# Warm-up matmuls before the first tensor-engine work, and self-attention rotation and head masking split into separate key and query steps across the vector and scalar engines

A Trainium2 kernel in raw Bass, reviewed for correctness before it was run.

## The reference

~~~python
import numpy as np
import jax
import jax.numpy as jnp
def _softmax(x, axis=-1):
    return jax.nn.softmax(x, axis=axis)
def _gelu(x):
    return jax.nn.gelu(x, approximate=True)
def _silu(x):
    return jax.nn.silu(x)
def _sigmoid(x):
    return jax.nn.sigmoid(x)
def _layernorm(x, axis=-1, eps=1e-05):
    m = jnp.mean(x, axis=axis, keepdims=True)
    v = jnp.var(x, axis=axis, keepdims=True)
    return (x - m) / jnp.sqrt(v + eps)
def _scatter_add(tgt, idx, src, axis=0):
    return tgt.at[idx].add(src)
def _segment_sum(src, seg, n):
    return jax.ops.segment_sum(src, seg, n)
kernel_name = 'mk_decoder_preln_d1_seqx_r8_e9571b'
def setup_inputs(seed: int=0):
    np.random.seed(seed)
    _w = jnp.asarray
    def _rec_inputs():
        import jax
        import jax.numpy as jnp
        _rk = jax.random.key(seed)
        x = -0.0003929 + 0.9999 * jax.random.normal(jax.random.fold_in(_rk, 1), (16, 64, 128), jnp.float32)
        _lenS = 64 - jax.random.randint(jax.random.fold_in(_rk, 7), (16,), 0, max(1, 64 // 4) + 1, jnp.int32)
        _lenS2 = 64 - jax.random.randint(jax.random.fold_in(_rk, 8), (16,), 0, max(1, 64 // 4) + 1, jnp.int32)
        _ctx_768P = jax.random.normal(jax.random.fold_in(_rk, 11), (16, 16, 96), jnp.float32)
        _ctx_768c = jax.random.dirichlet(jax.random.fold_in(_rk, 511), 0.3 * jnp.ones((16,), jnp.float32), (16, 64))
        _ctx_768t = jnp.einsum('bsk,bkd->bsd', _ctx_768c, _ctx_768P)
        _ctx_768t = _ctx_768t * jax.lax.rsqrt(jnp.mean(jnp.square(_ctx_768t)) + 1e-12) * 0.953939
        ctx_768 = 2.09791e-05 + 1.00001 * (_ctx_768t + 0.3 * jax.random.normal(jax.random.fold_in(_rk, 611), (16, 64, 96), jnp.float32))
        return (x, ctx_768)
    x, ctx_768 = _rec_inputs()
    def _L0_attn_setup():
        import jax, jax.numpy as jnp
        import numpy as np
        HIDDEN = 128
        HEADS = 16
        HEAD_DIM = HIDDEN // HEADS
        ROPE_BASE = 10000.0
        def _rope_cos_sin(seq_len, dim):
            inv_freq = 1.0 / ROPE_BASE ** (jnp.arange(0, dim, 2, dtype=jnp.float32) / dim)
            t = jnp.arange(seq_len, dtype=jnp.float32)
            freqs = jnp.einsum('i,j->ij', t, inv_freq)
            emb = jnp.concatenate([freqs, freqs], axis=-1)
            return (jnp.cos(emb), jnp.sin(emb))
        def _apply_rope(x, cos, sin):
            x1, x2 = (x[..., 0::2], x[..., 1::2])
            c = cos[..., :x1.shape[-1]]
            s = sin[..., :x1.shape[-1]]
            return jnp.concatenate([x1 * c - x2 * s, x1 * s + x2 * c], axis=-1)
        key = jax.random.key(seed)
        ks = jax.random.split(key, 9)
        B, S = (4, 256)
        lim = 1.0 / np.sqrt(HIDDEN)
        def lin(kw, kb):
            W = jax.random.uniform(kw, (HIDDEN, HIDDEN), jnp.float32, -lim, lim)
            b = jax.random.uniform(kb, (HIDDEN,), jnp.float32, -lim, lim)
            return (W, b)
        Wq, bq = lin(ks[0], ks[1])
        Wk, bk = lin(ks[2], ks[3])
        Wv, bv = lin(ks[4], ks[5])
        Wo, bo = lin(ks[6], ks[7])
        x = jax.random.normal(ks[8], (B, S, HIDDEN), jnp.float32)
        return {'x': x, 'Wq': Wq, 'bq': bq, 'Wk': Wk, 'bk': bk, 'Wv': Wv, 'bv': bv, 'Wo': Wo, 'bo': bo}
    _L0_attn_all = _L0_attn_setup()
    _L0_attn_in = {k: v for k, v in _L0_attn_all.items() if k in ('Wq', 'bq', 'Wk', 'bk', 'Wv', 'bv', 'Wo', 'bo')}
    del _L0_attn_all
    def _L0_xattn_setup():
        import jax, jax.numpy as jnp
        import numpy as np
        HEADS = 8
        DIM_HEAD = 64
        QUERY_DIM = 128
        CONTEXT_DIM = 96
        INNER = HEADS * DIM_HEAD
        key = jax.random.key(seed)
        ks = jax.random.split(key, 7)
        B, Sq, Skv = (4, 512, 128)
        x = jax.random.normal(ks[0], (B, Sq, QUERY_DIM), dtype=jnp.float32)
        context = jax.random.normal(ks[1], (B, Skv, CONTEXT_DIM), dtype=jnp.float32)
        Wq = jax.random.normal(ks[2], (QUERY_DIM, INNER), dtype=jnp.float32) * QUERY_DIM ** (-0.5)
        Wk = jax.random.normal(ks[3], (CONTEXT_DIM, INNER), dtype=jnp.float32) * CONTEXT_DIM ** (-0.5)
        Wv = jax.random.normal(ks[4], (CONTEXT_DIM, INNER), dtype=jnp.float32) * CONTEXT_DIM ** (-0.5)
        Wo = jax.random.normal(ks[5], (INNER, QUERY_DIM), dtype=jnp.float32) * INNER ** (-0.5)
        bo = jax.random.normal(ks[6], (QUERY_DIM,), dtype=jnp.float32) * 0.01
        return {'x': x, 'context': context, 'Wq': Wq, 'Wk': Wk, 'Wv': Wv, 'Wo': Wo, 'bo': bo}
    _L0_xattn_all = _L0_xattn_setup()
    _L0_xattn_in = {k: v for k, v in _L0_xattn_all.items() if k in ('Wq', 'Wk', 'Wv', 'Wo', 'bo')}
    del _L0_xattn_all
    def _L0_ffn_setup():
        import jax, jax.numpy as jnp
        import numpy as np
        B, L, D = (4, 256, 128)
        E, K, S = (8, 2, 2)
        F = 176
        SCALE = 1.0
        INIT = 0.02
        def _swiglu(x, wg, wu, wd):
            return jax.nn.silu(x @ wg) * (x @ wu) @ wd
        key = jax.random.key(seed)
        ks = jax.random.split(key, 8)
        return {'hidden_states': jax.random.normal(ks[0], (B, L, D), jnp.float32), 'gate_w': jax.random.normal(ks[1], (D, E), jnp.float32) * INIT, 'exp_gate': jax.random.normal(ks[2], (E, D, F), jnp.float32) * INIT, 'exp_up': jax.random.normal(ks[3], (E, D, F), jnp.float32) * INIT, 'exp_down': jax.random.normal(ks[4], (E, F, D), jnp.float32) * INIT, 'sh_gate': jax.random.normal(ks[5], (S, D, F), jnp.float32) * INIT, 'sh_up': jax.random.normal(ks[6], (S, D, F), jnp.float32) * INIT, 'sh_down': jax.random.normal(ks[7], (S, F, D), jnp.float32) * INIT}
    _L0_ffn_all = _L0_ffn_setup()
    _L0_ffn_in = {k: v for k, v in _L0_ffn_all.items() if k in ('gate_w', 'exp_gate', 'exp_up', 'exp_down', 'sh_gate', 'sh_up', 'sh_down')}
    del _L0_ffn_all
    return {'x': x, 'ctx_768': ctx_768, 'L0_attn_Wq': _L0_attn_in['Wq'], 'L0_attn_bq': _L0_attn_in['bq'], 'L0_attn_Wk': _L0_attn_in['Wk'], 'L0_attn_bk': _L0_attn_in['bk'], 'L0_attn_Wv': _L0_attn_in['Wv'], 'L0_attn_bv': _L0_attn_in['bv'], 'L0_attn_Wo': _L0_attn_in['Wo'], 'L0_attn_bo': _L0_attn_in['bo'], 'L0_xattn_Wq': _L0_xattn_in['Wq'], 'L0_xattn_Wk': _L0_xattn_in['Wk'], 'L0_xattn_Wv': _L0_xattn_in['Wv'], 'L0_xattn_Wo': _L0_xattn_in['Wo'], 'L0_xattn_bo': _L0_xattn_in['bo'], 'L0_ffn_gate_w': _L0_ffn_in['gate_w'], 'L0_ffn_exp_gate': _L0_ffn_in['exp_gate'], 'L0_ffn_exp_up': _L0_ffn_in['exp_up'], 'L0_ffn_exp_down': _L0_ffn_in['exp_down'], 'L0_ffn_sh_gate': _L0_ffn_in['sh_gate'], 'L0_ffn_sh_up': _L0_ffn_in['sh_up'], 'L0_ffn_sh_down': _L0_ffn_in['sh_down']}
def reference(x, ctx_768, L0_attn_Wq, L0_attn_bq, L0_attn_Wk, L0_attn_bk, L0_attn_Wv, L0_attn_bv, L0_attn_Wo, L0_attn_bo, L0_xattn_Wq, L0_xattn_Wk, L0_xattn_Wv, L0_xattn_Wo, L0_xattn_bo, L0_ffn_gate_w, L0_ffn_exp_gate, L0_ffn_exp_up, L0_ffn_exp_down, L0_ffn_sh_gate, L0_ffn_sh_up, L0_ffn_sh_down):
    import jax
    import jax.numpy as jnp
    def _L0_attn_ref(x, Wq, bq, Wk, bk, Wv, bv, Wo, bo):
        import jax, jax.numpy as jnp
        import numpy as np
        HIDDEN = 128
        HEADS = 16
        HEAD_DIM = HIDDEN // HEADS
        ROPE_BASE = 10000.0
        def _rope_cos_sin(seq_len, dim):
            inv_freq = 1.0 / ROPE_BASE ** (jnp.arange(0, dim, 2, dtype=jnp.float32) / dim)
            t = jnp.arange(seq_len, dtype=jnp.float32)
            freqs = jnp.einsum('i,j->ij', t, inv_freq)
            emb = jnp.concatenate([freqs, freqs], axis=-1)
            return (jnp.cos(emb), jnp.sin(emb))
        def _apply_rope(x, cos, sin):
            x1, x2 = (x[..., 0::2], x[..., 1::2])
            c = cos[..., :x1.shape[-1]]
            s = sin[..., :x1.shape[-1]]
            return jnp.concatenate([x1 * c - x2 * s, x1 * s + x2 * c], axis=-1)
        B, S, _ = x.shape
        scale = HEAD_DIM ** (-0.5)
        def proj(W, b):
            y = jnp.einsum('bsd,ed->bse', x, W) + b
            return y.reshape(B, S, HEADS, HEAD_DIM).transpose(0, 2, 1, 3)
        q = proj(Wq, bq)
        k = proj(Wk, bk)
        v = proj(Wv, bv)
        cos, sin = _rope_cos_sin(S, HEAD_DIM)
        cos = cos[None, None]
        sin = sin[None, None]
        q = _apply_rope(q, cos, sin) * scale
        k = _apply_rope(k, cos, sin)
        attn = jnp.einsum('bhsd,bhtd->bhst', q, k)
        attn = jax.nn.softmax(attn, axis=-1)
        out = jnp.einsum('bhst,bhtd->bhsd', attn, v)
        out = out.transpose(0, 2, 1, 3).reshape(B, S, HIDDEN)
        return jnp.einsum('bsd,ed->bse', out, Wo) + bo
    def _L0_xattn_ref(x, context, Wq, Wk, Wv, Wo, bo):
        import jax, jax.numpy as jnp
        import numpy as np
        HEADS = 8
        DIM_HEAD = 64
        QUERY_DIM = 128
        CONTEXT_DIM = 96
        INNER = HEADS * DIM_HEAD
        B, Sq, _ = x.shape
        h, d = (HEADS, DIM_HEAD)
        scale = d ** (-0.5)
        q = (x @ Wq).reshape(B, Sq, h, d).transpose(0, 2, 1, 3)
        k = (context @ Wk).reshape(B, -1, h, d).transpose(0, 2, 1, 3)
        v = (context @ Wv).reshape(B, -1, h, d).transpose(0, 2, 1, 3)
        scores = jnp.einsum('bhid,bhjd->bhij', q, k) * scale
        attn = jax.nn.softmax(scores, axis=-1)
        out = jnp.einsum('bhij,bhjd->bhid', attn, v)
        out = out.transpose(0, 2, 1, 3).reshape(B, Sq, h * d)
        return out @ Wo + bo
    def _L0_ffn_ref(hidden_states, gate_w, exp_gate, exp_up, exp_down, sh_gate, sh_up, sh_down):
        import jax, jax.numpy as jnp
        import numpy as np
        B, L, D = (4, 256, 128)
        E, K, S = (8, 2, 2)
        F = 176
        SCALE = 1.0
        INIT = 0.02
        def _swiglu(x, wg, wu, wd):
            return jax.nn.silu(x @ wg) * (x @ wu) @ wd
        Bx, Lx, Dx = hidden_states.shape
        x = hidden_states.reshape(-1, Dx)
        T = x.shape[0]
        shared = jnp.zeros_like(x)
        for i in range(sh_gate.shape[0]):
            shared = shared + _swiglu(x, sh_gate[i], sh_up[i], sh_down[i])
        logits = x @ gate_w
        probs = jax.nn.softmax(logits.astype(jnp.float32), axis=-1)
        w, sel = jax.lax.top_k(probs, K)
        w = w / jnp.sum(w, axis=-1, keepdims=True)
        w = w.astype(hidden_states.dtype)
        Wte = jnp.zeros((T, exp_gate.shape[0]), hidden_states.dtype)
        Wte = Wte.at[jnp.arange(T)[:, None], sel].add(w)
        routed = jnp.zeros_like(x)
        for e in range(exp_gate.shape[0]):
            routed = routed + Wte[:, e:e + 1] * _swiglu(x, exp_gate[e], exp_up[e], exp_down[e])
        out = shared + SCALE * routed
        return out.reshape(Bx, Lx, Dx)
    x = x + _L0_attn_ref(_layernorm(x, axis=-1), L0_attn_Wq, L0_attn_bq, L0_attn_Wk, L0_attn_bk, L0_attn_Wv, L0_attn_bv, L0_attn_Wo, L0_attn_bo)
    x = x + _L0_xattn_ref(_layernorm(x, axis=-1), ctx_768, L0_xattn_Wq, L0_xattn_Wk, L0_xattn_Wv, L0_xattn_Wo, L0_xattn_bo)
    x = x + _L0_ffn_ref(_layernorm(x, axis=-1), L0_ffn_gate_w, L0_ffn_exp_gate, L0_ffn_exp_up, L0_ffn_exp_down, L0_ffn_sh_gate, L0_ffn_sh_up, L0_ffn_sh_down)
    return x
_drawn_inputs = setup_inputs
def setup_inputs(seed=0):
    import zlib
    import numpy as np
    out = dict(_drawn_inputs(seed))
    spreads = {}
    factors = {'L0_attn_Wq': 4.032,
     'L0_attn_bq': 8.0,
     'L0_attn_Wk': 3.958,
     'L0_attn_bk': 8.0,
     'L0_xattn_bo': 6.099,
     'L0_ffn_gate_w': 8.0,
     'L0_ffn_exp_gate': 8.0,
     'L0_ffn_exp_up': 8.0,
     'L0_ffn_exp_down': 8.0,
     'L0_ffn_sh_gate': 6.754,
     'L0_ffn_sh_up': 6.695,
     'L0_ffn_sh_down': 6.7}
    for name, (base, spread) in spreads.items():
        noise = np.random.default_rng([zlib.crc32(name.encode()), seed]).standard_normal(out[name].shape)
        drawn = base * np.exp(spread * noise) if base else spread * noise
        out[name] = jnp.asarray(drawn.astype(out[name].dtype))
    for name, factor in factors.items():
        out[name] = (out[name] * factor).astype(out[name].dtype)
    return out
~~~

## The kernel before

This version passed the check below.

Parts that the change does not touch are left out, as marked.

~~~python
from contextlib import ExitStack
import numpy as np
import concourse.bass as bass
from concourse import mybir
P = 128
B, S, D = 16, 64, 128
T = B * S
NT = T // P
HALF = T // 2
TPH = NT // 2
BPH = B // 2
H1, D1 = 16, 8
G, HG = 4, 4
H2, D2 = 8, 64
HP = H2 // 2
DC = 96
E, F, NSH = 8, 176, 2
FT = (E + NSH) * F
KT = -(-FT // P)
RT = E * F // P
assert RT * P == E * F
EPS = 1e-5
SCALE1, SCALE2 = D1 ** -0.5, D2 ** -0.5
NU1, NU = 16, 24
BLK = 8
WLO = 32
ORDER = list(range(RT, KT)) + list(range(RT)) + list(range(RT)) + list(range(RT, KT))
MISC = (["ln1_0", "q_0", "k_0", "ln1_1", "q_1", "k_1", "v_0", "cv_0", "cv_1", "q_2", "k_2", "v_1",
         "q_3", "k_3", "cv_2", "cv_3", "wo_0", "ln2_0", "kx_4"]
        + [f"xq_0_{i}" for i in range(HP)] + ["kx_5", "kx_6", "wo_1", "kx_7", "cv_4", "ln2_1"]
        + [f"xq_1_{i}" for i in range(HP)] + ["cv_5", "xwo_0", "cv_6", "xwo_1", "cv_7", "xwo_2"]
        + [f"xwo_{p}" for p in range(3, 6)] + ["ln3_0", "xwo_6", "gate_0", "xwo_7"]
        + ["wt_0", "ln3_1", "gate_1", "wt_1"])
LN = ["ln1_0", "ln1_1", "ln2_0", "ln2_1", "ln3_0", "ln3_1"]
def decoder_layer(nc, x, ctxT, attn_w, attn_b, bias_rows, xw_q, xw_k, xw_v, xw_o, gate_w, w_gate, w_up,
                  w_down, consts, rope, selector, out):
    f32, f16, i32 = mybir.dt.float32, mybir.dt.float16, mybir.dt.int32
    ALU, ACT, AX = mybir.AluOpType, mybir.ActivationFunctionType, mybir.AxisListType
    ctx = ExitStack()
    with ctx:
        def sb(name, shape, dt=f32):
            return ctx.enter_context(nc.sbuf_tensor(name, shape, dt))
        def sem(name):
            return ctx.enter_context(nc.semaphore(name))
# ... lines 45 to 49 left out
        xn_sb = sb("xn_sb", [P, 2, TPH, D])
        xnT = sb("xnT", [D, 2, T], f16)
        ctxT_sb = sb("ctxT_sb", [P, T])
        attn_w_sb = sb("attn_w_sb", [D, 2, 5, D], f16)
        wo_sb = sb("wo_sb", [D, D])
        attn_b_sb = sb("attn_b_sb", [D, 5])
        rows_sb = sb("rows_sb", [P, 2, D])
        xwq_sb = sb("xwq_sb", [D, 2, H2 * D2], f16)
        CH = H2 * D2
        xwk_sb = sb("xwk_sb", [P, CH])
# ... lines 60 to 62 left out
        gate_raw = sb("gate_raw", [D, E])
        gate_sb = sb("gate_sb", [D, 2, E], f16)
        wg_sb = sb("wg_sb", [D, 2, FT], f16)
        wu_sb = sb("wu_sb", [D, 2, FT], f16)
        wd_sb = sb("wd_sb", [P, 2, KT * D], f16)
        consts_sb = sb("consts_sb", [P, D + HG + 2 + G + E * E + 2 * 32])
        ident = consts_sb[:, 0:D]
        mask_h4 = consts_sb[:, D:D + HG]
# ... lines 71 to 76 left out
        QT = 4 * S
        t12 = sb("t12", [D, 2 * HALF])
        OT = t12
# ... lines 80 to 83 left out
        VM = sb("VM", [P, 2, NT, G, 2, 32])
# ... lines 85 to 88 left out
        NE = 4
# ... lines 90 to 94 left out
        NPT = 6
        PT = sb("PT", [P, NPT, BLK * S])
        PTx = sb("PTx", [P, 2, BLK, 2, S])
        OTx = t12[:, 0:2 * HP * P].rearrange("p (r k s) -> p r k s", r=2, k=HP)
        st = sb("st", [P, TPH, 6])
        mv = sb("mv", [P, 2, TPH, 2])
# ... lines 101 to 104 left out
        lm = sb("lm", [P, TPH])
        gt, eq = (qkr[:, i * TPH * E * E:(i + 1) * TPH * E * E].rearrange("p (n e f) -> p n e f", n=TPH, e=E)
                  for i in range(2))
        rank = sb("rank", [P, TPH, E])
# ... lines 109 to 113 left out
        wte = sb("wte", [P, TPH, E])
        wT = sb("wT", [P, T], f16)
        ffn = qG[:, :, :].rearrange("p g t -> p (g t)").rearrange("p (n t) -> p n t", t=HALF)
        sg, hu, hh = ffn[:, 0:2, :], ffn[:, 2:4, :], ffn[:, 4:6, :]
        hs = ffn[:, 6:8, :].bitcast(f16).rearrange("p r (i t) -> p r i t", i=2)
        raw = qG[:, :, :].rearrange("p g t -> p (g t)")
        attn_raw, xwq_raw = raw[:, 0:5 * D], raw[:, 5 * D:5 * D + CH]
        y_sb = x2_sb
        bank = [ctx.enter_context(nc.psum_tensor(f"bank{i}", [P, 512], f32)) for i in range(8)]
        sbank = lambda u: bank[u % 3]
        tbank = lambda u: bank[3 + u % 2]
        kxbank = lambda i: bank[min(3 + i, 5)]
        pvb = bank[5]
        gbank = lambda u: bank[u % 2]
        ubank = lambda u: bank[2 + u % 2]
        wbank = bank[4]
        ld = {n: sem(f"ld_{n}") for n in ("x0", "x1", "ctx", "aw", "wo", "ab", "rows", "xq", "xk", "xv", "xo", "gw",
                                          "cst", "rope", "sel")}
        chunk_in = [sem(f"chunk_in{i}") for i in range(2)]
        chunk_hi = sem("chunk_hi")
        chunk_lo = sem("chunk_lo")
        aw_hi, aw_lo = sem("aw_hi"), sem("aw_lo")
        padded = sem("padded")
        zeroed = sem("zeroed")
        dve_c = sem("dve_c")
        pool_c = sem("pool_c")
        act_c = sem("act_c")
        misc_full = [sem(f"misc_full{i}") for i in range(2)]
        misc_free = [sem(f"misc_free{i}") for i in range(2)]
        gw_split = sem("gw_split")
        kx_full, kx_free = sem("kx_full"), sem("kx_free")
        xn_ready = sem("xn_ready")
        var_ready = sem("var_ready")
        rstd_ready = sem("rstd_ready")
        xnT_hi = sem("xnT_hi")
        rot_ready = sem("rot_ready")
        q0_masked = sem("q0_masked")
        q_masked = sem("q_masked")
        k_masked = sem("k_masked")
        vm_ready = sem("vm_ready")
        s_full = sem("s_full")
        s_sub = sem("s_sub")
        e_ready = sem("e_ready")
        r_ready = sem("r_ready")
        p_ready = sem("p_ready")
        t_full = sem("t_full")
        t_copied = sem("t_copied")
        pv_full = sem("pv_full")
# ... lines 162 to 177 left out
        def misc(name):
            i = MISC.index(name)
            return i % 2, i // 2
        def misc_claim(pe, name):
            b, n = misc(name)
            if n:
                pe.wait_ge(misc_free[b], n)
            return bank[6 + b], misc_full[b]
        def misc_read(eng, name):
            b, n = misc(name)
# ... lines 188 to 193 left out
        CHUNKS = []
# ... lines 195 to 200 left out
        CHUNK_AT = [3, 4, 7, 8, 10, 11, 12, 13, 16, 17, 18, 20, 21]
# ... lines 202 to 208 left out
        def _(sp):
            def load(name, dst, src):
                sp.dma_start(dst, src).then_inc(ld[name], 16)
            def load_x(hf):
                sp.dma_start(x_sb[:, hf * TPH:(hf + 1) * TPH, :],
                             x[hf * HALF:(hf + 1) * HALF].rearrange("(n p) d -> p n d", p=P)).then_inc(ld[f"x{hf}"], 16)
            load_x(0)
            load("xk", xwk_sb[0:DC, :], xw_k)
# ... lines 217 to 225 left out
            load("sel", sel_sb[:], selector)
            for c, (src, _, r, cols) in enumerate(CHUNKS):
                if c >= 2:
                    sp.wait_ge(chunk_lo, c - 1)
                dst = stage[c % 2][0:r, 0:cols.stop - cols.start]
                if len(src.shape) == 3:
                    dst = dst.rearrange("p (k d) -> p k d", d=D)
                sp.dma_start(dst, src).then_inc(chunk_in[c % 2], 16)
            for hf in range(2):
                sp.wait_ge(y_ready, hf + 1)
                sp.dma_start(out[hf * HALF:(hf + 1) * HALF].rearrange("(n p) d -> p n d", p=P),
                             y_sb[:, hf * TPH:(hf + 1) * TPH, :]).then_inc(stored, 16)
            sp.wait_ge(stored, 32)
        @block.gpsimd
        def _(pool):
            def rest(dst, src, k):
                pool.wait_ge(aw_hi, k)
                nc.gpsimd.tensor_tensor(dst[1], src, dst[0], ALU.subtract).then_inc(aw_lo, 1)
            def inverse_std(k):
                pool.wait_ge(var_ready, k + 1)
                if k >= 2:
                    pool.wait_ge(xn_ready, k - 1)
                nc.gpsimd.tensor_scalar(ve[:, k % 2, :], mv[:, k % 2, :, 1], EPS, None, ALU.add).then_inc(pool_c, 1)
                pool.wait_ge(pool_c, k + 2)
                nc.gpsimd.tensor_tensor(rstd[:, k % 2, :], ve[:, k % 2, :], minus_half[:],
                                        ALU.pow).then_inc(rstd_ready, 1)
            def mask_q(quad):
                pool.wait_ge(rot_ready, quad + 1)
                nc.gpsimd.tensor_tensor(qG[:, :, quad * QT:(quad + 1) * QT],
                                        qr[:, quad % 2, :].unsqueeze(1).broadcast_to([D, G, QT]),
                                        mask_g.unsqueeze(2).broadcast_to([D, G, QT]), ALU.mult).then_inc(q_masked, 1)
            def mask_k(quad):
                pool.wait_ge(rot_ready, quad + 1)
                nc.gpsimd.tensor_tensor(
                    kM[:, 4 * quad:4 * quad + 4],
                    kr[:, quad % 2, :].rearrange("p (b t) -> p b t", t=S).unsqueeze(2).broadcast_to([D, 4, HG, S]),
                    mask_h4.unsqueeze(1).unsqueeze(3).broadcast_to([D, 4, HG, S]), ALU.mult).then_inc(k_masked, 1)
            def split_chunk(c):
                _, dst, r, cols = CHUNKS[c]
                pool.wait_ge(chunk_hi, c + 1)
                nc.gpsimd.tensor_tensor(dst[0:r, 1, cols], stage[c % 2][0:r, 0:cols.stop - cols.start],
                                        dst[0:r, 0, cols], ALU.subtract).then_inc(chunk_lo, 1)
            def split_h(u):
                r = rows(ORDER[u])
                pool.wait_ge(h_hi, u + 1)
                nc.gpsimd.tensor_tensor(hs[0:r, u % 2, 1, :], hh[0:r, u % 2, :], hs[0:r, u % 2, 0, :],
                                        ALU.subtract).then_inc(h_lo, 1)
            def divide(u):
                pool.wait_ge(r_ready, u - NU1 + 1)
                v = ex[:, u % NE, :].rearrange("p (c t) -> p c t", t=S)
                nc.gpsimd.tensor_tensor(v, v, rs[:, u % NE, :].unsqueeze(2).broadcast_to([P, BLK, S]),
                                        ALU.mult).then_inc(p_ready, 1)
            def x2_bias(hf):
                b, n = misc(f"wo_{hf}")
                pool.wait_ge(misc_free[b], n + 1)
                tl = slice(hf * TPH, (hf + 1) * TPH)
                nc.gpsimd.tensor_tensor(x2b_sb[:, tl, :], x2_sb[:, tl, :],
                                        rows_sb[:, 1:2, :].broadcast_to([P, TPH, D]), ALU.add).then_inc(xb_ready, 1)
            nc.gpsimd.memset(minus_half[:], -0.5).then_inc(pool_c, 1)
            pool.wait_ge(pool_c, 1)
            inverse_std(0)
            rest([attn_w_sb[:, i].rearrange("p k d -> p (k d)") for i in range(2)], attn_raw, 1)
            inverse_std(1)
            rest([xwq_sb[:, i] for i in range(2)], xwq_raw, 2)
            nc.gpsimd.memset(VM[:], 0.0).then_inc(zeroed, 1)
            nc.gpsimd.memset(wT[:], 0.0).then_inc(zeroed, 1)
            pool.wait_ge(ld["rows"], 16)
            pool.wait_ge(xn_ready, 2)
            nc.gpsimd.tensor_tensor(xb_sb[:], x_sb[:], rows_sb[:, 0:1, :].broadcast_to([P, NT, D]),
                                    ALU.add).then_inc(xb_ready, 1)
            nc.gpsimd.memset(PTx[:], 0.0).then_inc(zeroed, 1)
            mask_q(1)
            mask_q(2)
            mask_k(2)
            for c in range(3):
                split_chunk(c)
            mask_q(3)
            mask_k(3)
            for c in range(3, 8):
                split_chunk(c)
# ... lines 306 to 326 left out
        def _(act):
            def copy_kx(i):
                hp, hf = i % HP, i // HP
                if hf == 0:
                    act.wait_ge(kx_full, i + 1)
                    ps, free = kxbank(i), kx_free
                else:
                    ps, free = misc_read(act, f"kx_{i}")
                if i == 0:
                    act.wait_ge(ld["cst"], 16)
                src = ps[:, :].rearrange("p (b t) -> p b t", t=S)
                for j in range(2):
                    ins = nc.scalar.activation(kxM[:, hp, hf * BPH:(hf + 1) * BPH, j, :], src, ACT.Copy,
                                               scale=mask_h2[:, j:j + 1])
                ins.then_inc(free, 1)
            def split_weights(dst, src, name):
                act.wait_ge(ld[name], 16)
                nc.scalar.copy(dst, src).then_inc(aw_hi, 1)
            def chunk_float16(c):
                _, dst, r, cols = CHUNKS[c]
                landed(act, c)
                nc.scalar.copy(dst[0:r, 0, cols], stage[c % 2][0:r, 0:cols.stop - cols.start]).then_inc(chunk_hi, 1)
            def copy_xnT(stage, hf):
                ps, _ = misc_read(act, f"ln{stage}_{hf}")
                nc.scalar.copy(xnT[:, 0, hf * HALF:(hf + 1) * HALF], ps[:, :]).then_inc(xnT_hi, 1)
            def copy_v(hf):
                if hf == 0:
                    act.wait_ge(zeroed, 1)
                ps, free = misc_read(act, f"v_{hf}")
                for b2 in range(2):
                    for h2 in range(2):
                        src = ps[b2 * S:(b2 + 1) * S, :].rearrange("p (n a h d) -> p n a h d", a=2, h=2, d=D1)[:, :, :, h2, :]
                        dst = VM[h2 * S:(h2 + 1) * S, b2, hf * TPH:(hf + 1) * TPH].rearrange(
                            "p n g a c -> p (n g) a c")
                        for a in range(2):
                            col = (2 * a + h2) * D1
                            ins = nc.scalar.copy(dst[:, :, a, col:col + D1], src[:, :, a, :])
                ins.then_inc(free, 1)
            def mask_q0():
                act.wait_ge(rot_ready, 1)
                act.wait_ge(aw_lo, 2)
                for g in range(G):
                    nc.scalar.activation(qG[:, g, 0:QT], qr[:, 0, :], ACT.Copy,
                                         scale=mask_g[:, g:g + 1]).then_inc(q0_masked, 1)
            def exponentials(u):
                act.wait_ge(s_sub, u + 1)
                if u >= NE:
                    act.wait_ge(t_full, u - NE + 1)
                nc.scalar.activation(ex[:, u % NE, :], sh[:, u % 2, :], ACT.Exp,
                                     scale=SCALE1 if u < NU1 else SCALE2).then_inc(e_ready, 1)
            def copy_t(u):
                act.wait_ge(t_full, u + 1)
                if u < NU1:
                    if u >= NPT:
                        act.wait_ge(pv_full, (u - NPT) // 4 + 1)
                    nc.scalar.copy(PT[:, u % NPT, :], tbank(u)[:, :]).then_inc(t_copied, 1)
                else:
                    if u == NU1:
                        act.wait_ge(zeroed, 3)
# ... lines 386 to 399 left out
            def bias_ot(quad):
                act.wait_ge(pv_copied, quad + 1)
                o = OT[:, quad * QT:(quad + 1) * QT]
                nc.scalar.activation(o, o, ACT.Identity, bias=attn_b_sb[:, 4:5]).then_inc(ot_ready, 1)
            def copy_xq(hf):
                act.wait_ge(s_full, NU1 if hf else NU1 // 2)
                for hp in range(HP):
                    ps, free = misc_read(act, f"xq_{hf}_{hp}")
                    nc.scalar.copy(qx[:, hp, hf * HALF:(hf + 1) * HALF], ps[:, :]).then_inc(free, 1)
            def copy_otx(p):
                act.wait_ge(pv_full, 4 + p + 1)
# ... lines 411 to 425 left out
            def h_float16(u):
                r = rows(ORDER[u])
                act.wait_ge(h_ready, u + 1)
                if u >= 2:
                    act.wait_ge(down_done, u - 1)
                nc.scalar.copy(hs[0:r, u % 2, 0, :], hh[0:r, u % 2, :]).then_inc(h_hi, 1)
            act.dma_start(ctxT_sb[0:DC, :], ctxT).then_inc(ld["ctx"], 16)
            act.dma_start(consts_sb[:], consts).then_inc(ld["cst"], 16)
            act.dma_start(attn_b_sb[:], attn_b).then_inc(ld["ab"], 16)
            split_weights(attn_w_sb[:, 0].rearrange("p k d -> p (k d)"), attn_raw, "aw")
            copy_xnT(1, 0)
            split_weights(xwq_sb[:, 0], xwq_raw, "xq")
            copy_kx(0)
            copy_kx(1)
            copy_xnT(1, 1)
            mask_q0()
            copy_kx(2)
            for j in range(NU + 4):
                if j == 16:
                    copy_t(14)
                    copy_t(15)
                if j == 18:
                    copy_kx(7)
                    copy_t(16)
                    copy_xnT(2, 1)
                    copy_cv(4)
                if j == 19:
                    copy_xq(1)
# ... lines 454 to 467 left out
                if j == 16:
                    bias_ot(2)
                if 2 <= j < NU + 2 and not 16 <= j <= 19:
                    copy_t(j - 2)
                if j == 3:
# ... lines 473 to 511 left out
        def _(dve):
# ... lines 513 to 526 left out
            def normalise(k, src):
# ... lines 528 to 532 left out
                for n in range(TPH):
                    ins = nc.vector.tensor_scalar(xn_sb[:, hf, n, :], src[:, hf * TPH + n, :], mv[:, hf, n, 0:1],
                                                  rstd[:, hf, n:n + 1], ALU.subtract, ALU.mult)
                ins.then_inc(xn_ready, 1)
            def rest_xnT(k):
                tok = slice(k % 2 * HALF, (k % 2 + 1) * HALF)
                ps, free = misc_read(dve, LN[k])
                dve.wait_ge(xnT_hi, k + 1)
                nc.vector.tensor_tensor(xnT[:, 1, tok], ps[:, :], xnT[:, 0, tok], ALU.subtract).then_inc(free, 1)
            def rotate(quad):
                if quad == 0:
                    dve.wait_ge(ld["rope"], 16)
                    dve.wait_ge(ld["ab"], 16)
                if quad >= 1:
                    dve.wait_ge(rot_ready, quad)
                for k, name in enumerate("qk"):
                    ps, free = misc_read(dve, f"{name}_{quad}")
                    for i in range(2):
                        ins = nc.vector.scalar_tensor_tensor(
                            t12[:, (2 * k + i) * QT:(2 * k + i + 1) * QT].rearrange("p (b s) -> p b s", s=S),
                            ps[:, i * QT:(i + 1) * QT].rearrange("p (b s) -> p b s", s=S),
                            attn_b_sb[:, 2 * k + i:2 * k + i + 1],
                            rope_sb[:, i:i + 1, :].broadcast_to([D, 4, S]), ALU.add, ALU.mult)
                    ins.then_inc(free, 1)
                for name in "qk":
                    b, n = misc(f"{name}_{quad}")
                    dve.wait_ge(misc_free[b], n + 1)
                if quad == 2:
                    dve.wait_ge(q0_masked, G)
                if quad == 3:
                    dve.wait_ge(q_masked, 1)
                t = t12[:, :].rearrange("p (k i t) -> p k i t", k=2, i=2)
                nc.vector.tensor_tensor(qkr[:, quad % 2 * HALF:(quad % 2 + 1) * HALF].rearrange(
                    "p (k t) -> p k t", k=2), t[:, :, 0, :], t[:, :, 1, :], ALU.add).then_inc(rot_ready, 1)
                dve.wait_ge(rot_ready, quad + 1)
            def mask_k(quad):
                if quad == 0:
                    dve.wait_ge(ld["cst"], 16)
                for i in range(HG):
                    ins = nc.vector.tensor_scalar(kM[:, 4 * quad:4 * quad + 4, i, :],
                                                  kr[:, quad % 2, :].rearrange("p (b t) -> p b t", t=S),
                                                  mask_h4[:, i:i + 1], None, ALU.mult)
                ins.then_inc(k_masked, 1)
                dve.wait_ge(k_masked, quad + 1)
            def shift(u):
                dve.wait_ge(s_full, u + 1)
                v = sbank(u)[:, :].rearrange("p (c t) -> p c t", t=S)
                link(nc.vector.reduce_max(mx[:, u % 2, :], v, AX.X))
                if u >= 2:
                    dve.wait_ge(e_ready, u - 1)
                nc.vector.tensor_tensor(sh[:, u % 2, :].rearrange("p (c t) -> p c t", t=S), v,
                                        mx[:, u % 2, :].unsqueeze(2).broadcast_to([P, BLK, S]),
                                        ALU.subtract).then_inc(s_sub, 1)
            def sums(u):
                dve.wait_ge(e_ready, u + 1)
                if u >= NU1 + NE:
                    dve.wait_ge(p_ready, u - NU1 - NE + 1)
                link(nc.vector.reduce_sum(ls[:, u % NE, :], ex[:, u % NE, :].rearrange("p (c t) -> p c t", t=S), AX.X))
                nc.vector.reciprocal(rs[:, u % NE, :], ls[:, u % NE, :]).then_inc(r_ready, 1)
            def divide_ot(quad):
                dve.wait_ge(pv_full, quad + 1)
                link(nc.vector.reciprocal(rsum[:], pvb[:, QT:2 * QT]))
                if quad == 0:
                    dve.wait_ge(rot_ready, 4)
                nc.vector.tensor_tensor(OT[:, quad * QT:(quad + 1) * QT], pvb[:, 0:QT], rsum[:],
                                        ALU.mult).then_inc(pv_copied, 1)
                dve.wait_ge(pv_copied, quad + 1)
            def add_x2(hf):
                dve.wait_ge(xb_ready, 1)
                ps, free = misc_read(dve, f"wo_{hf}")
                tl = slice(hf * TPH, (hf + 1) * TPH)
                nc.vector.tensor_tensor(x2_sb[:, tl, :].rearrange("p n d -> p (n d)"), ps[:, :],
                                        xb_sb[:, tl, :].rearrange("p n d -> p (n d)"), ALU.add).then_inc(free, 1)
                b, n = misc(f"wo_{hf}")
                dve.wait_ge(misc_free[b], n + 1)
            def add_x3(p):
                if p in (0, TPH):
                    dve.wait_ge(xb_ready, 2 + p // TPH)
                ps, free = misc_read(dve, f"xwo_{p}")
                nc.vector.tensor_tensor(x3_sb[:, p, :], ps[:, 0:D], x2b_sb[:, p, :], ALU.add).then_inc(free, 1)
                if p % TPH == TPH - 1:
                    b, n = misc(f"xwo_{p}")
# ... lines 615 to 632 left out
            def route_rank():
                eqf = eq.rearrange("p n e f -> p n (e f)")
                link(nc.vector.tensor_tensor(eqf, eqf, tri.unsqueeze(1).broadcast_to([P, TPH, E * E]), ALU.mult))
                link(nc.vector.tensor_tensor(gt, gt, eq, ALU.add))
                link(nc.vector.reduce_sum(rank[:], gt, AX.X))
            def route_weights(hf):
# ... lines 639 to 645 left out
                nc.vector.tensor_tensor(wte[:], wk[:], wrec[:].unsqueeze(2).broadcast_to([P, TPH, E]),
                                        ALU.mult).then_inc(wte_ready, 1)
                dve.wait_ge(wte_ready, hf + 1)
            def split_wT(hf):
# ... lines 650 to 657 left out
            def hidden(u):
# ... lines 659 to 664 left out
                routed = k < RT
                dst = hu[0:r, u % 2, :] if routed else hh[0:r, u % 2, :]
                nc.vector.tensor_tensor(dst, ubank(u)[0:r, :], sg[0:r, u % 2, :], ALU.mult).then_inc(hu_ready, 1)
                dve.wait_ge(hu_ready, u + 1)
                if routed:
                    dve.wait_ge(w_full, routed_before(u) + 1)
                    nc.vector.tensor_tensor(hh[:, u % 2, :], wbank[:, :], hu[:, u % 2, :], ALU.mult).then_inc(h_ready, 1)
                else:
                    dve.sem_inc(h_ready, 1)
            def rest_h(u):
# ... lines 675 to 679 left out
            def add_y(hf):
                dve.wait_ge(down_done, KT * (hf + 1))
                tl = slice(hf * TPH, (hf + 1) * TPH)
                nc.vector.tensor_tensor(y_sb[:, tl, :].rearrange("p n d -> p (n d)"), pvb[:, :],
                                        x3_sb[:, tl, :].rearrange("p n d -> p (n d)"), ALU.add).then_inc(y_ready, 1)
            for t in (ctxT_sb, xwk_sb, xwv_sb):
                nc.vector.memset(t[DC:P, :], 0.0).then_inc(padded, 1)
            dve.wait_ge(ld["x0"], 16)
            statistics(0, x_sb)
            normalise(0, x_sb)
            dve.wait_ge(ld["x1"], 16)
            statistics(1, x_sb)
            rest_xnT(0)
            normalise(1, x_sb)
            rotate(0)
            mask_k(0)
            rest_xnT(1)
            for j in range(NU + 4):
                if j < NU:
                    shift(j)
                if 0 <= j - 5 - NU1 < NT:
                    add_x3(j - 5 - NU1)
                if NU1 < j < NU and j not in (18, 20):
                    sums(j - 1)
                if j == NU - 1:
                    sums(j)
                if j == 17:
                    add_x2(1)
                    statistics(3, x2_sb)
                    sums(17)
                    normalise(3, x2_sb)
                if j == 1:
                    rotate(1)
                if j == 2:
                    mask_k(1)
                if j == 3:
                    rotate(2)
                if j == 8:
                    rotate(3)
                if j == 10:
                    dve.wait_ge(ld["gw"], 16)
                    nc.vector.tensor_copy(gate_sb[:, 0, :], gate_raw[:]).then_inc(gw_split, 1)
                    dve.wait_ge(gw_split, 1)
                    nc.vector.tensor_tensor(gate_sb[:, 1, :], gate_raw[:], gate_sb[:, 0, :],
                                            ALU.subtract).then_inc(gw_split, 1)
                if j == 9:
                    divide_ot(0)
# ... lines 727 to 781 left out
        def _(pe):
            mm = nc.tensor.matmul
            claimed = [0]
            def claim(name):
                assert MISC[claimed[0]] == name, (MISC[claimed[0]], name)
                claimed[0] += 1
                return misc_claim(pe, name)
            def mm3(ps, w, x, start=True, stop=True):
                mm(ps, w[0], x[0], start=start, stop=False)
                mm(ps, w[0], x[1], start=False, stop=False)
                return mm(ps, w[1], x[0], start=False, stop=stop)
            def tokens(a, b):
                return xnT[:, 0, a:b], xnT[:, 1, a:b]
            def context_keys(i):
                hp, hf = i % HP, i // HP
                if i == 0:
                    pe.wait_ge(ld["ctx"], 16)
                    pe.wait_ge(ld["xk"], 16)
                    pe.wait_ge(padded, 3)
                if hf == 0:
                    if i == 3:
                        pe.wait_ge(kx_free, 3)
                    ps, full = kxbank(i), kx_full
                else:
                    ps, full = claim(f"kx_{i}")
                mm(ps[:, :], xwk_sb[:, hp * P:(hp + 1) * P], ctxT_sb[:, hf * HALF:(hf + 1) * HALF],
                   start=True, stop=True).then_inc(full, 1)
            def transpose_xn(stage, hf):
                ps, full = claim(f"ln{stage}_{hf}")
                if stage == 1 and hf == 0:
                    pe.wait_ge(ld["cst"], 16)
                pe.wait_ge(xn_ready, 2 * (stage - 1) + hf + 1)
                for n in range(TPH):
                    ins = nc.tensor.transpose(ps[:, n * P:(n + 1) * P], xn_sb[:, hf, n, :], ident)
                ins.then_inc(full, 1)
            def xnT_wait(stage, hf):
                b, n = misc(f"ln{stage}_{hf}")
                pe.wait_ge(misc_free[b], n + 1)
            def queries_keys(quad):
                if quad == 0:
                    pe.wait_ge(aw_lo, 1)
                xnT_wait(1, quad // 2)
                for k, name in enumerate("qk"):
                    ps, full = claim(f"{name}_{quad}")
                    for i in range(2):
                        ins = mm3(ps[:, i * QT:(i + 1) * QT], [attn_w_sb[:, s, 2 * k + i, :] for s in range(2)],
                                  tokens(quad * QT, (quad + 1) * QT))
                    ins.then_inc(full, 1)
            def values(hf):
                xnT_wait(1, hf)
                ps, full = claim(f"v_{hf}")
                for n in range(TPH):
                    t = (hf * TPH + n) * P
                    ins = mm3(ps[:, n * P:(n + 1) * P], tokens(t, t + P), [attn_w_sb[:, s, 4, :] for s in range(2)])
                ins.then_inc(full, 1)
            def context_values(p):
                ps, full = claim(f"cv_{p}")
                if p == 0:
                    pe.wait_ge(ld["xv"], 16)
                mm(ps[:, :], ctxT_sb[:, p * P:(p + 1) * P], xwv_sb[:, :], start=True, stop=True).then_inc(full, 1)
            def scores(u):
                if u >= 3:
                    pe.wait_ge(s_sub, u - 2)
                if u < NU1:
                    quad, g = u // 4, u % 4
                    if quad == 0:
                        pe.wait_ge(q0_masked, g + 1)
                    else:
                        pe.wait_ge(q_masked, quad)
                    if g == 0:
                        pe.wait_ge(k_masked, quad + 1)
                    for pp in range(2):
                        for b2 in range(2):
                            b = 4 * quad + 2 * pp + b2
                            ins = mm(sbank(u)[b2 * S:(b2 + 1) * S, pp * HG * S:(pp + 1) * HG * S],
                                     qG[:, g, b * S:(b + 1) * S], kM[:, b].rearrange("p i t -> p (i t)"),
                                     start=True, stop=True)
                else:
                    p = u - NU1
                    if p % TPH == 0:
# ... lines 862 to 913 left out
            def project_o(hf):
                ps, full = claim(f"wo_{hf}")
                pe.wait_ge(ot_ready, 2 * hf + 2)
                if hf == 0:
                    pe.wait_ge(ld["wo"], 16)
                for n in range(TPH):
                    t = (hf * TPH + n) * P
                    ins = mm(ps[:, n * P:(n + 1) * P], OT[:, t:t + P], wo_sb[:, :], start=True, stop=True)
                ins.then_inc(full, 1)
            def cross_queries(hf):
                if hf == 0:
                    pe.wait_ge(aw_lo, 2)
                xnT_wait(2, hf)
                for hp in range(HP):
                    ps, full = claim(f"xq_{hf}_{hp}")
                    mm3(ps[:, :], [xwq_sb[:, s, hp * P:(hp + 1) * P] for s in range(2)],
                        tokens(hf * HALF, (hf + 1) * HALF)).then_inc(full, 1)
            def cross_attend(p):
                u = NU1 + p
# ... lines 933 to 944 left out
            def cross_project(p):
                if p == 0:
                    pe.wait_ge(ld["xo"], 16)
                ps, full = claim(f"xwo_{p}")
                pe.wait_ge(pv_copied, 4 + p + 1)
# ... lines 950 to 983 left out
            def spread_w(u):
# ... lines 985 to 987 left out
                if routed_before(u) == hf * RT:
                    b, n = misc(f"wt_{hf}")
                    pe.wait_ge(misc_free[b], n + 1)
                    if hf == 0:
                        pe.wait_ge(ld["sel"], 16)
                if routed_before(u):
                    pe.wait_ge(h_ready, u)
                mm(wbank[:, :], sel_sb[:, k * P:(k + 1) * P], wT[:, hf * HALF:(hf + 1) * HALF],
                   start=True, stop=True).then_inc(w_full, 1)
            def expert_down(u):
                hf, k = u // KT, ORDER[u]
# ... lines 999 to 1003 left out
                w = [wd_sb[0:r, s, k * D:(k + 1) * D] for s in range(2)]
                first, last = u % KT == 0, u % KT == KT - 1
                pe.wait_ge(h_hi, u + 1)
                for n in range(TPH):
                    for s in range(2):
                        mm(pvb[:, n * P:(n + 1) * P], hs[0:r, u % 2, 0, n * P:(n + 1) * P], w[s],
                           start=(first and n == 0 and s == 0), stop=False, skip_group_check=True)
                pe.wait_ge(h_lo, u + 1)
                for n in range(TPH):
                    ins = mm(pvb[:, n * P:(n + 1) * P], hs[0:r, u % 2, 1, n * P:(n + 1) * P], w[0],
                             start=False, stop=last, skip_group_check=True)
                ins.then_inc(down_done, 1)
            context_keys(0)
            transpose_xn(1, 0)
            context_keys(1)
            queries_keys(0)
            transpose_xn(1, 1)
            context_keys(2)
            scores(0)
            scores(1)
            queries_keys(1)
            scores(2)
            context_keys(3)
            values(0)
            context_values(0)
            context_values(1)
            scores(3)
            for i in range(NU):
# ... lines 1032 to 1034 left out
                transpose_p(i)
                if i + 4 < NU and not 12 <= i <= 19:
                    scores(i + 4)
                if i == 0:
# ... lines 1039 to 1120 left out
def kernel(**inputs):
# ... lines 1122 to 1146 left out
    args = [nc.dram_tensor(k, v.shape, mybir.dt.from_np(v.dtype), kind="ExternalInput").ap()
            for k, v in arrays.items()]
    out = nc.dram_tensor("out_dram", (T, D), mybir.dt.float32, kind="ExternalOutput").ap()
# ... lines 1150 to 1153 left out
~~~

## The change

The tensor engine starts with nine matmuls over a zeroed scratch buffer, so that its clock is already raised when real work arrives. Keys are now projected, rotated and signalled before queries, through separate semaphores `k_rotated` and `q_rotated`. The key mask of the first quad can then run on the scalar engine while the vector engine rotates and masks the queries. The aim is to shorten the path to the first scores without changing any value.

~~~diff
--- before.py
+++ after.py
@@ -22,12 +22,13 @@
 EPS = 1e-5
 SCALE1, SCALE2 = D1 ** -0.5, D2 ** -0.5
 NU1, NU = 16, 24
 BLK = 8
+WARM = 9
 WLO = 32
 ORDER = list(range(RT, KT)) + list(range(RT)) + list(range(RT)) + list(range(RT, KT))
-MISC = (["ln1_0", "q_0", "k_0", "ln1_1", "q_1", "k_1", "v_0", "cv_0", "cv_1", "q_2", "k_2", "v_1",
-         "q_3", "k_3", "cv_2", "cv_3", "wo_0", "ln2_0", "kx_4"]
+MISC = (["ln1_0", "k_0", "q_0", "ln1_1", "k_1", "q_1", "v_0", "cv_0", "cv_1", "k_2", "q_2", "v_1",
+         "k_3", "q_3", "cv_2", "cv_3", "wo_0", "ln2_0", "kx_4"]
         + [f"xq_0_{i}" for i in range(HP)] + ["kx_5", "kx_6", "wo_1", "kx_7", "cv_4", "ln2_1"]
         + [f"xq_1_{i}" for i in range(HP)] + ["cv_5", "xwo_0", "cv_6", "xwo_1", "cv_7", "xwo_2"]
         + [f"xwo_{p}" for p in range(3, 6)] + ["ln3_0", "xwo_6", "gate_0", "xwo_7"]
         + ["wt_0", "ln3_1", "gate_1", "wt_1"])
@@ -132,8 +133,9 @@
         chunk_in = [sem(f"chunk_in{i}") for i in range(2)]
         chunk_hi = sem("chunk_hi")
         chunk_lo = sem("chunk_lo")
         aw_hi, aw_lo = sem("aw_hi"), sem("aw_lo")
+        blank_ready = sem("blank_ready")
         padded = sem("padded")
         zeroed = sem("zeroed")
         dve_c = sem("dve_c")
         pool_c = sem("pool_c")
@@ -145,9 +147,9 @@
         xn_ready = sem("xn_ready")
         var_ready = sem("var_ready")
         rstd_ready = sem("rstd_ready")
         xnT_hi = sem("xnT_hi")
-        rot_ready = sem("rot_ready")
+        k_rotated, q_rotated = sem("k_rotated"), sem("q_rotated")
         q0_masked = sem("q0_masked")
         q_masked = sem("q_masked")
         k_masked = sem("k_masked")
         vm_ready = sem("vm_ready")
@@ -249,14 +251,14 @@
                 pool.wait_ge(pool_c, k + 2)
                 nc.gpsimd.tensor_tensor(rstd[:, k % 2, :], ve[:, k % 2, :], minus_half[:],
                                         ALU.pow).then_inc(rstd_ready, 1)
             def mask_q(quad):
-                pool.wait_ge(rot_ready, quad + 1)
+                pool.wait_ge(q_rotated, quad + 1)
                 nc.gpsimd.tensor_tensor(qG[:, :, quad * QT:(quad + 1) * QT],
                                         qr[:, quad % 2, :].unsqueeze(1).broadcast_to([D, G, QT]),
                                         mask_g.unsqueeze(2).broadcast_to([D, G, QT]), ALU.mult).then_inc(q_masked, 1)
             def mask_k(quad):
-                pool.wait_ge(rot_ready, quad + 1)
+                pool.wait_ge(k_rotated, quad + 1)
                 nc.gpsimd.tensor_tensor(
                     kM[:, 4 * quad:4 * quad + 4],
                     kr[:, quad % 2, :].rearrange("p (b t) -> p b t", t=S).unsqueeze(2).broadcast_to([D, 4, HG, S]),
                     mask_h4.unsqueeze(1).unsqueeze(3).broadcast_to([D, 4, HG, S]), ALU.mult).then_inc(k_masked, 1)
@@ -280,8 +282,9 @@
                 pool.wait_ge(misc_free[b], n + 1)
                 tl = slice(hf * TPH, (hf + 1) * TPH)
                 nc.gpsimd.tensor_tensor(x2b_sb[:, tl, :], x2_sb[:, tl, :],
                                         rows_sb[:, 1:2, :].broadcast_to([P, TPH, D]), ALU.add).then_inc(xb_ready, 1)
+            nc.gpsimd.memset(sh[:, 0, :], 0.0).then_inc(blank_ready, 1)
             nc.gpsimd.memset(minus_half[:], -0.5).then_inc(pool_c, 1)
             pool.wait_ge(pool_c, 1)
             inverse_std(0)
             rest([attn_w_sb[:, i].rearrange("p k d -> p (k d)") for i in range(2)], attn_raw, 1)
@@ -361,14 +364,14 @@
                         for a in range(2):
                             col = (2 * a + h2) * D1
                             ins = nc.scalar.copy(dst[:, :, a, col:col + D1], src[:, :, a, :])
                 ins.then_inc(free, 1)
-            def mask_q0():
-                act.wait_ge(rot_ready, 1)
-                act.wait_ge(aw_lo, 2)
-                for g in range(G):
-                    nc.scalar.activation(qG[:, g, 0:QT], qr[:, 0, :], ACT.Copy,
-                                         scale=mask_g[:, g:g + 1]).then_inc(q0_masked, 1)
+            def mask_k0():
+                act.wait_ge(k_rotated, 1)
+                for i in range(HG):
+                    ins = nc.scalar.activation(kM[:, 0:4, i, :], kr[:, 0, :].rearrange("p (b t) -> p b t", t=S),
+                                               ACT.Copy, scale=mask_h4[:, i:i + 1])
+                ins.then_inc(k_masked, 1)
             def exponentials(u):
                 act.wait_ge(s_sub, u + 1)
                 if u >= NE:
                     act.wait_ge(t_full, u - NE + 1)
@@ -436,10 +439,10 @@
             copy_xnT(1, 0)
             split_weights(xwq_sb[:, 0], xwq_raw, "xq")
             copy_kx(0)
             copy_kx(1)
+            mask_k0()
             copy_xnT(1, 1)
-            mask_q0()
             copy_kx(2)
             for j in range(NU + 4):
                 if j == 16:
                     copy_t(14)
@@ -542,39 +545,40 @@
             def rotate(quad):
                 if quad == 0:
                     dve.wait_ge(ld["rope"], 16)
                     dve.wait_ge(ld["ab"], 16)
-                if quad >= 1:
-                    dve.wait_ge(rot_ready, quad)
-                for k, name in enumerate("qk"):
+                for k, name, ready in ((1, "k", k_rotated), (0, "q", q_rotated)):
+                    if quad:
+                        dve.wait_ge(ready, quad)
                     ps, free = misc_read(dve, f"{name}_{quad}")
+                    t = t12[:, k * HALF:(k + 1) * HALF].rearrange("p (i b s) -> p i b s", i=2, s=S)
                     for i in range(2):
                         ins = nc.vector.scalar_tensor_tensor(
-                            t12[:, (2 * k + i) * QT:(2 * k + i + 1) * QT].rearrange("p (b s) -> p b s", s=S),
-                            ps[:, i * QT:(i + 1) * QT].rearrange("p (b s) -> p b s", s=S),
+                            t[:, i], ps[:, i * QT:(i + 1) * QT].rearrange("p (b s) -> p b s", s=S),
                             attn_b_sb[:, 2 * k + i:2 * k + i + 1],
                             rope_sb[:, i:i + 1, :].broadcast_to([D, 4, S]), ALU.add, ALU.mult)
                     ins.then_inc(free, 1)
-                for name in "qk":
                     b, n = misc(f"{name}_{quad}")
                     dve.wait_ge(misc_free[b], n + 1)
-                if quad == 2:
-                    dve.wait_ge(q0_masked, G)
-                if quad == 3:
-                    dve.wait_ge(q_masked, 1)
-                t = t12[:, :].rearrange("p (k i t) -> p k i t", k=2, i=2)
-                nc.vector.tensor_tensor(qkr[:, quad % 2 * HALF:(quad % 2 + 1) * HALF].rearrange(
-                    "p (k t) -> p k t", k=2), t[:, :, 0, :], t[:, :, 1, :], ALU.add).then_inc(rot_ready, 1)
-                dve.wait_ge(rot_ready, quad + 1)
-            def mask_k(quad):
-                if quad == 0:
-                    dve.wait_ge(ld["cst"], 16)
+                    if k and quad == 2:
+                        dve.wait_ge(k_masked, 1)
+                    if not k and quad == 3:
+                        dve.wait_ge(q_masked, 1)
+                    dst = (kr if k else qr)[:, quad % 2, :].rearrange("p (b s) -> p b s", s=S)
+                    nc.vector.tensor_tensor(dst, t[:, 0], t[:, 1], ALU.add).then_inc(ready, 1)
+            def mask_q0():
+                dve.wait_ge(q_rotated, 1)
+                dve.wait_ge(aw_lo, 2)
+                for g in range(G):
+                    nc.vector.tensor_scalar(qG[:, g, 0:QT], qr[:, 0, :], mask_g[:, g:g + 1], None,
+                                            ALU.mult).then_inc(q0_masked, 1)
+            def mask_k1():
+                dve.wait_ge(k_rotated, 2)
                 for i in range(HG):
-                    ins = nc.vector.tensor_scalar(kM[:, 4 * quad:4 * quad + 4, i, :],
-                                                  kr[:, quad % 2, :].rearrange("p (b t) -> p b t", t=S),
+                    ins = nc.vector.tensor_scalar(kM[:, 4:8, i, :], kr[:, 1, :].rearrange("p (b t) -> p b t", t=S),
                                                   mask_h4[:, i:i + 1], None, ALU.mult)
                 ins.then_inc(k_masked, 1)
-                dve.wait_ge(k_masked, quad + 1)
+                dve.wait_ge(k_masked, 2)
             def shift(u):
                 dve.wait_ge(s_full, u + 1)
                 v = sbank(u)[:, :].rearrange("p (c t) -> p c t", t=S)
                 link(nc.vector.reduce_max(mx[:, u % 2, :], v, AX.X))
@@ -592,9 +596,10 @@
             def divide_ot(quad):
                 dve.wait_ge(pv_full, quad + 1)
                 link(nc.vector.reciprocal(rsum[:], pvb[:, QT:2 * QT]))
                 if quad == 0:
-                    dve.wait_ge(rot_ready, 4)
+                    dve.wait_ge(k_rotated, 4)
+                    dve.wait_ge(q_rotated, 4)
                 nc.vector.tensor_tensor(OT[:, quad * QT:(quad + 1) * QT], pvb[:, 0:QT], rsum[:],
                                         ALU.mult).then_inc(pv_copied, 1)
                 dve.wait_ge(pv_copied, quad + 1)
             def add_x2(hf):
@@ -690,10 +695,11 @@
             dve.wait_ge(ld["x1"], 16)
             statistics(1, x_sb)
             rest_xnT(0)
             normalise(1, x_sb)
+            dve.wait_ge(ld["cst"], 16)
             rotate(0)
-            mask_k(0)
+            mask_q0()
             rest_xnT(1)
             for j in range(NU + 4):
                 if j < NU:
                     shift(j)
@@ -710,9 +716,9 @@
                     normalise(3, x2_sb)
                 if j == 1:
                     rotate(1)
                 if j == 2:
-                    mask_k(1)
+                    mask_k1()
                 if j == 3:
                     rotate(2)
                 if j == 8:
                     rotate(3)
@@ -820,9 +826,9 @@
             def queries_keys(quad):
                 if quad == 0:
                     pe.wait_ge(aw_lo, 1)
                 xnT_wait(1, quad // 2)
-                for k, name in enumerate("qk"):
+                for k, name in ((1, "k"), (0, "q")):
                     ps, full = claim(f"{name}_{quad}")
                     for i in range(2):
                         ins = mm3(ps[:, i * QT:(i + 1) * QT], [attn_w_sb[:, s, 2 * k + i, :] for s in range(2)],
                                   tokens(quad * QT, (quad + 1) * QT))
@@ -1012,8 +1018,12 @@
                 for n in range(TPH):
                     ins = mm(pvb[:, n * P:(n + 1) * P], hs[0:r, u % 2, 1, n * P:(n + 1) * P], w[0],
                              start=False, stop=last, skip_group_check=True)
                 ins.then_inc(down_done, 1)
+            blank = sh[:, 0, :].bitcast(f16)
+            pe.wait_ge(blank_ready, 1)
+            for _ in range(WARM):
+                mm(bank[7][:, :], blank[:, 0:P], blank[:, 512:1024], start=True, stop=True)
             context_keys(0)
             transpose_xn(1, 0)
             context_keys(1)
             queries_keys(0)
~~~

## The check

The check is the build for the chip, then a run in the instruction-level simulator with its race detector on. The run must end, and the outputs must be finite and agree with the reference within bounds. The ways it can end:

A. it passes
B. a data race: two accesses to the same memory (SBUF, PSUM or DRAM) that nothing orders, a PSUM bank conflict among them
C. a semaphore race: a wait that different increments can meet, or an increment or clear that is not ordered with a wait and can change what the wait sees
D. deadlock or hang: instructions wait on each other for ever, whether the build finds the cycle, the simulator stops, or the run times out
E. NaN or inf turns up in an output or on the way
F. wrong values: finite, but they differ from the reference by more than the check allows
G. a read of memory that was never written or still holds another tile's data, or an access out of bounds
H. the build refuses the kernel: no space, an operand or instruction that the hardware rules do not allow, or a check of the builder such as low-precision accumulation
I. the chip stops the program with an error

## The review, before the run

**Warm-up operands.** Pool zeroes `sh[:, 0, :]` as its first instruction, and the tensor engine waits on `blank_ready` before reading. With `sh` in float32 at 512 columns, the float16 view has 1024, so `0:P` and `512:1024` lie inside the zeroed bytes.

The next writer of that half is `shift(0)`. It waits on `s_full >= 1`, which the last matmul of `scores(0)` raises later in the same in-order stream. That orders both the tensor-engine reads and the Pool write before it. The declaration of `sh` is not shown, so its dtype and lack of aliasing are inferred from its use.

**Warm-up output.** Bank 7 is misc bank 1, and its first owner is now `k_0` (index 1, n = 0). Only the tensor engine touches the bank before `misc_full[1]` is raised. `k_0` starts with `start=True`, so leftover zeros and bits are harmless.

**Misc bank order.** The claims in `queries_keys` go k then q, matching the new `MISC`.
- `k_0` takes bank 7 with no wait. `q_0` takes bank 6 and needs `misc_free[0] >= 1`, already required by `xnT_wait`.
- `ln1_1` takes bank 7 after `k_0` is freed. `k_1` needs `misc_free[0] >= 2`; `q_1` needs `misc_free[1] >= 2`.
- `k_2` is index 9 (bank 7, n = 4) and `q_2` index 10 (bank 6, n = 5). `k_3` and `q_3` are 12 and 13, both n = 6. Each waits for the preceding owner of its bank, which is freed without needing the new claim.

**Start-up cycle check.**
- Scalar `mask_k0` waits for `k_rotated >= 1`. That needs `k_0`, which needs `aw_lo >= 1` and `rest_xnT(0)`. The scalar work behind those (`copy_xnT(1, 0)` and the first weight split) is earlier in its stream.
- Vector `mask_q0` waits for `aw_lo >= 2`. Pool needs `aw_hi >= 2` and `var_ready >= 2`, both issued earlier.
- `rest_xnT(1)` needs `copy_xnT(1, 1)`, which now follows `mask_k0`. `mask_k0` depends only on the key half of `rotate(0)`. `context_keys(2)` precedes `scores(0)`, so `copy_kx(2)` is fed. No cycle appears.

**`k_masked` has three producers**, so it deserves the least trust. The scalar engine gives 1. The vector engine's `mask_k1` runs at j = 2, after `shift(0)` waited on `s_full`, and `scores(0)` waited for `k_masked >= 1`. The second increment is therefore ordered after the first. `mask_k1` then waits for 2 before `rotate(2)` raises `k_rotated` to 3, which releases Pool's `mask_k(2)`. No wait can be met by a different increment.

**`kr`, `qr` reuse.**
- `kr[:, 0]` at quad 2 is guarded by `dve.wait_ge(k_masked, 1)`; `kr[:, 1]` at quad 3 by the wait for 2 in `mask_k1`.
- `qr[:, 1]` at quad 3 is guarded by `q_masked >= 1`.
- `qr[:, 0]` at quad 2 lost its `q0_masked` wait, and its reader is now the vector engine. `shift(3)` precedes `rotate(2)` and waits for `s_full >= 4`, hence `q0_masked >= 4`.

**`t12`.** Each half is written after `wait_ge(ready, quad)`. Its add waits for the bank's `misc_free`, raised by the second write. `divide_ot(0)` waits for both counters at 4 before `OT` reuses the buffer.

**Same-engine reads after writes.** `mask_q0` waits for `q_rotated >= 1` and `mask_k1` for `k_rotated >= 2`. This closes the gap left by dropping the wait at the end of `rotate`. The Trainium skill page on VectorE says pipeline drain alone does not make such a read safe.

**`qG` over the raw weights.** The wait `aw_lo >= 2` moved with `mask_q0`. It covers Pool's reads, and through `aw_hi` the scalar reads. Pool's `mask_q(1)` needs `q_rotated >= 2`, which follows in vector order.

**Constants.** The vector engine waits for `ld["cst"]` before `rotate(0)`, so Pool inherits it through the rotation counters. The scalar engine waited in `copy_kx(0)`.

**Shapes and numerics.** The `p (i b s)` view gives the old `(2k+i)*QT` offsets, and bias and weight indices are unchanged. Masking by ACT.Copy with a per-partition scale is the form already used in `copy_kx`.

Chances: A 0.91, B 0.03, C 0.01, D 0.015, E 0.005, F 0.01, G 0.01, H 0.01, I 0.00.

Forecast: A.

## The result

The version passed the check.

## Why

No earlier try and no run with a part removed is shown. The pass says that the whole version holds. The orderings below come from reading the code, and every "would have" is not run.

**Warm-up on bank 7.** `mm(bank[7][:, :], blank[:, 0:P], blank[:, 512:1024], start=True, stop=True)` writes the bank that `k_0` owns next. `k_0` has index 1 in `MISC`, so `misc_claim` gives bank 7 with n = 0 and no wait. That is safe because both writers are the tensor engine and the warm-up matmuls raise no `misc_full`. A `.then_inc(misc_full[1], 1)` on one of them would have let the vector engine read the bank before the keys were there.

**Reuse of `sh`.** Pool's memset of `sh[:, 0, :]` reaches `shift(0)` through `pe.wait_ge(blank_ready, 1)`, the tensor engine's order, and `dve.wait_ge(s_full, u + 1)`. The memset has its own semaphore. Had it counted on `pool_c`, `pool.wait_ge(pool_c, 1)` could have been met before `minus_half` was written.

**Three producers of `k_masked`.**
- The scalar engine's `mask_k0` gives the first count. `scores(0)` waits for 1, and `shift(0)` waits for `scores(0)`.
- `mask_k1` comes at j = 2 in the same vector stream as `shift(0)`, so it gives the second count. It then waits: `dve.wait_ge(k_masked, 2)`.
- Pool's `mask_k(2)` waits for `k_rotated >= 3`, raised by `rotate(2)` at j = 3, and gives the third.

The tensor engine's order gives the same: `scores(0)`, with its wait for 1, stands before `queries_keys(1)`, whose `k_1` is needed by `mask_k1` through `rotate(1)`. Moving `mask_k1` alone before `shift(0)` would have left the vector engine waiting for its own later `rotate(1)`.

**`qG` over the raw weights.** `xwq_raw` is columns 640 to 1151 of the flattened `qG`. `mask_q0` writes columns 1024 to 1279 for g = 1, which hits its last 128. Pool still reads those for the low half until `aw_lo` reaches 2, and `dve.wait_ge(aw_lo, 2)` moved to the vector engine with the masking. Without it the write would race Pool's read.

**Rotation buffers.** For quad 0, `kr[:, 0]` is now read by the scalar engine, so quad 2 gains `dve.wait_ge(k_masked, 1)`. `qr[:, 0]` lost its `q0_masked` wait. Its reader is now the vector engine itself, and `shift(3)`, which precedes `rotate(2)` at j = 3, needs `s_full >= 4` and therefore `q0_masked >= 4`. Pool's read of `qr[:, 1]` is covered by `dve.wait_ge(q_masked, 1)` at quad 3.

**Same-engine reads.** The wait that ended the old `rotate` is gone. `mask_q0` opens with `dve.wait_ge(q_rotated, 1)` and `mask_k1` with `dve.wait_ge(k_rotated, 2)`. The Trainium skill's "VectorE: DVE Perf Modes" says that the drain after an instruction does not make the next instruction's read safe.

**No cycle at the start.** In scalar order `mask_k0` stands before `copy_xnT(1, 1)`. It waits only for the key half of `rotate(0)`, which needs `k_0`, which needs work earlier in every stream. `transpose_xn(1, 1)` claims bank 7 at n = 1, freed by that same key half. Waiting there for something after `rest_xnT(1)` would have closed a cycle.

**Order of names.** `MISC`, `queries_keys` and `rotate` all changed to k before q. The assert in `claim` checks the tensor engine's order against `MISC`.

The result does not single out any of these waits as necessary. The declarations of `sh`, `qG` and `qkr` are left out, so their shapes are inferred from use. Nothing shown says whether the kernel got faster.

## On a chip

The pass leaves open whether the warm-up pays: by the cold rate on the skill's TensorE page, nine matmuls of 512 columns take about 3.84 µs against a free-running activity window of 3.413 µs, so a full busy window is not assured, and whether all-zero operands count as activity is not stated. Values do not depend on that, since the code discards the warm-up output. No chip run is shown.

## The review in hindsight

The review forecast A and was right. The deciding step was counting `k_masked` across its three producers: "The second increment is therefore ordered after the first", which follows the chain from `mask_k0` through `scores(0)` and `shift(0)` to `mask_k1`. That closed the place that the review itself trusted least. The tensor engine's order closes it as well, since `k_1` is issued after `scores(0)`; the review did not use that.

The dropped `q0_masked` wait was also closed by counts, through `shift(3)` and `s_full >= 4`, and not merely by noting that reader and writer are now one engine.

On `qG` the review named the right wait but did not say which columns overlap. The flattened offsets show that, of the four writes of `mask_q0`, only the one for g = 1 reaches `xwq_raw`. That is a gap in detail and changes nothing in the conclusion.

## What to carry to other kernels

When masking or similar work moves from one engine to another, move with it every wait that guarded its inputs and the memory it overwrites, unless the new engine already waited for the same thing earlier in its stream, and look again at each wait that named the old engine. When a semaphore gains a producer on another engine, write out which increment supplies each count and what orders it after the one before. When a wait at the end of a shared step is dropped, find the wait at each reader, readers on the same engine included, since the drain between two vector instructions does not make the second's read of the first's output safe.
